# A change to a kernel

A Trainium2 kernel in raw Bass. Each change is traced through the code before it is run; then its result is given, and at the end why.

## The inputs

From the reference program:

~~~python
kernel_name = 'mk_xattn_ffn_d1_seqx_r2_1772a6'
~~~

The reference program's inputs, by name, type and shape:

~~~text
x: float32 [4, 2048, 512]
ctx_1024: float32 [4, 154, 512]
L0_xattn_Wq: float32 [1024, 512]
L0_xattn_Wk: float32 [512, 512]
L0_xattn_Wv: float32 [256, 512]
L0_xattn_Wo: float32 [512, 512]
L0_xattn_lam: float32 []
L0_xattn_g: float32 [512]
L0_ffn_ln1_g: float32 [512]
L0_ffn_ln1_b: float32 [512]
L0_ffn_w1: float32 [2048, 512]
L0_ffn_b1: float32 [2048]
L0_ffn_ln2_g: float32 [2048]
L0_ffn_ln2_b: float32 [2048]
L0_ffn_w2: float32 [512, 2048]
L0_ffn_b2: float32 [512]
~~~

## The kernel

This version passes the check below. Parts that the changes do not touch are left out, as marked.

~~~python
import math
from contextlib import ExitStack
import concourse.bass as bass
from concourse import mybir
F32 = mybir.dt.float32
F16 = mybir.dt.float16
ALU = mybir.AluOpType
ACT = mybir.ActivationFunctionType
AX = mybir.AxisListType
P = 128
D = 512
KD = D // P
BATCH, T, S = 4, 2048, 154
H, KV, DH = 16, 8, 32
HID = 2048
JH = HID // P
TB = 512
TT = TB // P
NBLK = BATCH * T // TB
BLK_PER_BATCH = T // TB
UNITS = 2 * H
KUNITS = 2 * KV
QM = UNITS * DH // P
UPT = P // DH
SR = S - P
SPAD = P + DH
STK = 3 * DH
STKM = STK + 2
# ... lines 29 to 67 left out
PAIR = 2 * UPT
QDMA = 3 * UPT * 16
def key_unit(slot):
    u = UPT * ORDER[slot // UPT] + slot % UPT
# ... lines 72 to 75 left out
def wait(eng, sem, c, per, k):
    if isinstance(c, int) and c * per + k <= 0:
        return
    eng.wait_ge(sem, c * per + k)
# ... lines 80 to 84 left out
def build(nc, x, ctx, wq, wk, wv, wo, lam, g, ln1_g, ln1_b, w1, b1, ln2_g, ln2_b, w2, b2, out):
    x_blk = x.rearrange("b t d -> (b t) d").rearrange("(c s p) d -> c p s d", s=TT, p=P)
    out_blk = out.rearrange("b t d -> (b t) d").rearrange("(c s p) d -> c p s d", s=TT, p=P)
    k_store = nc.dram_tensor("k_store", (STKM, KUNITS, BATCH, SPAD), F16, kind="Internal").ap()
    v_store = nc.dram_tensor("v_store", (BATCH, P, KV * DH + QM // 2 * P), F32, kind="Internal").ap()
    VM = KV * DH
    with ExitStack() as es:
        def sb(name, shape, dt):
            return es.enter_context(nc.sbuf_tensor(name, shape, dt))
        def sem(name):
            return es.enter_context(nc.semaphore(name))
# ... lines 96 to 110 left out
        wqT_hi, wqT_lo = sb("wqT_hi", [P, KD, 2 * H * DH], F16), sb("wqT_lo", [P, KD, 2 * H * DH], F16)
# ... lines 112 to 124 left out
        wabs, wmean = sb("wabs", [P, 2, len(W1_CUTS) - 1], F32), sb("wmean", [P, 2], F32)
        wtotal = sb("wtotal", [P, 2], F32)
        wscale, wstep = sb("wscale", [P, 2], F32), sb("wstep", [P, 2], F32)
        b1ln16 = sb("b1ln16", [P, KD, 2], F16)
        g2_row, out_const = sb("g2_row", [P, D], F32), sb("out_const", [P, D], F32)
        k_att = sb("k_att", [P, KUNITS, SPAD], F16)
        v_att = sb("v_att", [P, VM + QM // 2 * P], F32)
        stack_raw = sb("stack_raw", [P, UNITS * TB // 2], F32)
        stack = stack_raw[:].bitcast(F16).rearrange("p (u t) -> p u t", u=UNITS)
        ctxT = stack_raw[:, 0:KD * BATCH * S].rearrange("p (k b s) -> p k b s", k=KD, b=BATCH)
        o1 = KD * BATCH * S
        wkT = stack_raw[:, o1:o1 + KD * D].rearrange("p (k n) -> p k n", k=KD)
        wvT = stack_raw[:, o1 + KD * D:o1 + KD * (D + VM)].rearrange("p (k n) -> p k n", k=KD)
        o2 = o1 + KD * (D + VM)
        NSTG = 5
        stage = stack_raw[:, o2:o2 + NSTG * D].rearrange("p (n d) -> p n d", n=NSTG)
        ARENA = 2 * 5 * TB + 3 * TT * D + JH * TB - TT * D
        arena = sb("arena", [P, ARENA], F32)
        cut = [0]
        def part(words):
            cut[0] += words
            assert cut[0] <= ARENA
            return arena[:, cut[0] - words:cut[0]]
        probs_raw = part(2 * 5 * TB)
        probs = probs_raw.rearrange("p (b n t) -> p b n t", b=2, n=5)
        x_in = probs_raw[:, 0:TT * D].rearrange("p (s d) -> p s d", s=TT)
        negmax = probs_raw[:, 6 * TB:6 * TB + TT * UNITS].rearrange("p (t u) -> p t u", t=TT)
        negmax16 = probs_raw[:, 6 * TB + TT * UNITS:6 * TB + TT * (UNITS + P // 2)].bitcast(F16).rearrange(
            "p (t e u) -> p t e u", t=TT, u=UNITS)
        def x_split(tt):
            at = 4 * TB + tt * D if tt < 2 else 8 * TB + (tt - 2) * D
            return probs_raw[:, at:at + D].bitcast(F16).rearrange("p (e d) -> p e d", e=2)
        xrows16 = part(KD * TB).bitcast(F16).rearrange("p (e k t) -> p e k t", e=2, k=KD)
        x_res_raw = part(TT * D)
        x_res = x_res_raw.rearrange("p (s d) -> p s d", s=TT)
        gg_raw = part(JH * TB)
        gg16 = gg_raw.bitcast(F16).rearrange("p (j e t) -> p j e t", j=JH, e=2)
        q32 = sb("q32", [P, 2, TB], F32)
        p16 = sb("p16", [P, 2, 2, TB], F16)
        p16_raw = p16[:].rearrange("p a b t -> p (a b t)").bitcast(F32)
        ln2_rows, pick = p16_raw[0:4, 2 * P:2 * P + D], p16_raw[0:4, 0:2 * P].rearrange("p (e n) -> p e n", e=2)
        rows16 = sb("rows16", [P, 2, KD, TB], F16)
        x_in0 = rows16[:].rearrange("p e k t -> p (e k t)").bitcast(F32).rearrange("p (s d) -> p s d", s=TT)
        attn16 = rows16
        q16 = sb("q16", [P, 2, 2, 2, TB], F16)
        q_pair = [q16[:, 0], q16[:, 1]]
        attn_raw = sb("attn_raw", [P, 9 * TB], F32)
        attn = attn_raw[:, 0:2 * TB].rearrange("p (b t) -> p b t", b=2)
        attn_sq = attn_raw[:, 2 * TB:4 * TB].rearrange("p (b t) -> p b t", b=2)
        o_first, l_first, cross_a, cross_b, l_prod = (attn_raw[:, n * TB:(n + 1) * TB] for n in range(4, 9))
        xhat = attn_raw[:, 0:TT * D].rearrange("p (s d) -> p s d", s=TT)
        gelu_t = attn_raw[:, 0:NG * TB].rearrange("p (b t) -> p b t", b=NG)
        gsq_t = attn_raw[:, NG * TB:2 * NG * TB].rearrange("p (b t) -> p b t", b=NG)
        acc = attn_raw[:, 2 * NG * TB:(2 * NG + 2) * TB].rearrange("p (e t) -> p e t", e=2)
        sq_acc = sb("sq_acc", [P, TB], F32)
        negmaxT = sq_acc[0:2 * UNITS, 0:TB // 2].bitcast(F16)
        signs = attn_raw[:, 0:8 * TB].bitcast(F16).rearrange("p (n t) -> p n t", n=16)
        sign_first = g2_row[:].bitcast(F16).rearrange("p (n t) -> p n t", n=2)
        k16 = attn_raw[:, 0:KV * BATCH * SPAD // 2].bitcast(F16).rearrange(
            "p (m e b s) -> p m e b s", m=KUNITS // UPT, e=2, b=BATCH)
        vec_rows = sq_acc[0:NV, 0:P]
        v_new = [attn_raw[:, at:at + 3 * TB // 2] for at in (6 * TB, 15 * TB // 2, 0, 3 * TB // 2)]
        v_first, v_second = attn_raw[:, 6 * TB:], attn_raw[:, 0:3 * TB]
        bias_sums = attn_raw[:, 8 * TB:8 * TB + 4 * JH].rearrange("p (e j) -> p e j", e=2)
        krows = k_att[0:2]
        ln2_16 = sb("ln2_16", [P, 2, 2, JH], F16)
        stats = sb("stats", [P, 2, TT, 6], F32)
        gate = sb("gate", [P, 1], F32)
        table = sb("table", [P, 2], F32)
        mv = sb("mv", [P, 2, TT, 2], F32)
        var = sb("var", [P, 4, TT], F32)
        rstd = sb("rstd", [P, 4, TT], F32)
        rms_scale = sb("rms_scale", [P, TT], F32)
        offset1 = sb("offset1", [P, TT], F32)
        mean_g, meansq_g, var_g = sb("mean_g", [P, TT], F32), sb("meansq_g", [P, TT], F32), sb("var_g", [P, TT], F32)
        scale_g, shift_g = sb("scale_g", [P, TT], F32), sb("shift_g", [P, TT], F32)
        s_ident0, s_ident, s_consts = sem("ident_zero"), sem("ident_ready"), sem("consts_ready")
        s_vec, s_vect, s_vecc = sem("vectors_loaded"), sem("vectors_transposed"), sem("vectors_copied")
        s_w = [sem(f"ffn_weights_loaded{n}") for n in range(W_PIECES)]
        s_stage = [sem(f"stage_loaded{n}") for n in range(NSTG)]
        s_tile, s_tile_hi, s_tile_out = sem("tile_transposed"), sem("tile_hi"), sem("tile_out")
        s_gcol = sem("g_scaled")
        s_kv, s_k_hi, s_k_lo = sem("kv_product"), sem("k_hi"), sem("k_lo")
        s_kst, s_vst = sem("k_stored"), [sem("v_stored0"), sem("v_stored1")]
        s_krst, s_vnew = sem("key_rows_stored"), sem("v_new")
        s_krows, s_v0 = sem("key_rows"), sem("v_cleared")
        s_aabs = sem("abs_summed_by_scalar")
        s_abs, s_abssum, s_scale = sem("abs_summed"), sem("abs_total"), sem("scale_step")
        s_round, s_sign, s_ternT, s_ternC = (sem(n) for n in (
            "weights_rounded", "sign_ready", "ternary_transposed", "ternary_copied"))
        s_w2 = sem("w2_transposed")
        s_b1ln, s_l2, s_pick, s_lnrow, s_lncopy, s_spread, s_bias, s_rows = (sem(n) for n in (
            "b1ln_split", "ln2_split", "pick_ready", "ln2_product", "ln2_copied", "ln2_spread", "bias_ready", "rows_ready"))
        s_xin, s_xres, s_katt, s_vatt = (sem(n) for n in (
            "x_in_loaded", "x_res_loaded", "k_att_loaded", "v_att_loaded"))
        s_st1, s_ag1, s_var1, s_rstd1, s_xhat1 = (sem(n) for n in (
            "ln1_stats", "ln1_aggr", "ln1_var", "ln1_rstd", "ln1_rows"))
        s_off1 = sem("ln1_offsets")
        s_xt, s_xt_hi, s_xt_lo = sem("x_transposed"), sem("x_hi"), sem("x_lo")
        s_xr_hi, s_xr32, s_xr_lo, s_xd = sem("x_rows_hi"), sem("x_rows_f32"), sem("x_rows_lo"), sem("x_rows_transposed")
        s_q, s_q_hi, s_q_lo = sem("q_product"), sem("q_hi"), sem("q_lo")
        s_pair_seen = sem("q_pair_seen")
        s_qst = [sem("even_pair_stacked"), sem("odd_pair_stacked")]
        s_t, s_tmax, s_nmhi, s_nmlo, s_nmt, s_nmc, s_nmst = (sem(n) for n in (
            "row_scores", "row_max", "negmax_hi", "negmax_lo", "negmax_transposed", "negmax_copied", "negmax_stacked"))
        s_s, s_p, s_r_hi, s_r_lo, s_pv, s_ol1, s_o2, s_ol2, s_inv, s_att = (sem(n) for n in (
            "scores", "probs", "rest_probs_hi", "rest_probs_lo", "values_done", "first_copied", "second_values_read", "second_read", "inverse_sum", "attn_ready"))
        s_q32, s_y, s_out, s_diff = sem("q_copied"), sem("ffn_out_read"), sem("out_ready"), sem("attn_unscaled")
        s_att_hi, s_att_lo, s_sq, s_sqsum = sem("attn_hi"), sem("attn_lo"), sem("attn_square"), sem("attn_square_sum")
        s_rms, s_var2, s_rstd2, s_rsc = sem("rms_sum"), sem("rms_var"), sem("rms_rstd"), sem("rms_scaled")
        s_wo, s_mid, s_st2, s_ag2, s_var3, s_rstd3, s_xhat2 = (sem(n) for n in (
            "out_projected", "mid_ready", "ln2_stats", "ln2_aggr", "ln2_var", "ln2_rstd", "ln2_rows"))
        s_ht, s_ht_hi, s_ht_lo = sem("h_transposed"), sem("h_hi"), sem("h_lo")
        s_f1, s_gelu, s_gsq, s_gg_hi, s_gg_lo, s_acc = (sem(n) for n in (
            "hidden", "gelu", "gelu_square", "gelu_hi", "gelu_lo", "gelu_summed"))
        s_f2, s_sums, s_gln, s_rstd4, s_const = (sem(n) for n in (
            "ffn_out", "gelu_sums", "gelu_ln_step", "gelu_rstd", "const_added"))
        s_stored = [sem(f"out_stored{tt}") for tt in range(TT)]
        s_gstep, s_gscaled = sem("gelu_ln_small_step"), sem("gelu_ln_scaled")
        tiles = [(ctx[b, r:r + n, :], n, "ctx", (b, r)) for b in range(BATCH) for r, n in ((0, P), (P, SR))]
        tiles += [(wk[r * P:(r + 1) * P, :], P, "wk", r) for r in range(D // P)]
        tiles += [(wv[r * P:(r + 1) * P, :], P, "wv", r) for r in range(VM // P)]
        tiles += [(wo[r * P:(r + 1) * P, :], P, "wo", r) for r in range(KD)]
        tiles += [(wq[r * P:(r + 1) * P, :], P, "wq", r) for r in range(QM)]
        N_KV_TILES = 2 * BATCH + D // P + VM // P
        KGRP = [(m, pair) for m in range(KUNITS * DH // P) for pair in range(BATCH // 2)]
        NTERN = 2 * JH
        NVEC = len(vec_src) + 2
        T_KEYS, T_VALUES = 2 * BATCH + D // P, N_KV_TILES + 2
        TERN_BANK = (0, 1, 2, 4)
        def x_bank(c, tt):
            return (B_Q, B_O, B_L, B_Q)[tt] if c else tt
        VEC_AT = N_KV_TILES - 3
        def keys_beside(n):
            return [g for g in range(len(KGRP)) if T_KEYS + g // 2 == n]
        def values_beside(n):
            return [b for b in range(BATCH) if T_VALUES + b == n]
        def ternary_bank(n):
            return TERN_BANK[n % 4]
        def ternary_out(n):
            if n < JH:
                r = W1_ORDER[n]
                return w1T[:, :, r * P:(r + 1) * P], ps[:, ternary_bank(n), :].rearrange("p (k r) -> p k r", k=KD)
            q, r = divmod(n - JH, KD)
            return w2T[:, KD * q:KD * q + KD, r * P:(r + 1) * P], None
        def w1_region(r0, r1):
            if r1 <= 10:
                return arena[:, r0 * D:r1 * D]
            if r1 <= 14:
                return x_res_raw[:, (r0 - 10) * D:(r1 - 10) * D]
            return p16_raw[:, (r0 - 14) * D:(r1 - 14) * D]
        def weight_piece(g):
            n1 = len(W1_CUTS) - 1
            if g < n1:
                r0, r1 = W1_CUTS[g], W1_CUTS[g + 1]
                dst = w1_region(r0, r1)
                return dst, dst.rearrange("p (r d) -> p r d", d=D), w1.rearrange("(r p) d -> p r d", p=P)[:, r0:r1, :], (0, g)
            r = g - n1
            dst = gg_raw[:, r * HID:(r + 1) * HID]
            return dst, dst, w2.rearrange("(r p) h -> r p h", p=P)[r], (1, r)
        def natural(n):
            if n < JH:
                return w1_region(W1_ORDER[n], W1_ORDER[n] + 1), 0
            q, r = divmod(n - JH, KD)
            return gg_raw[:, r * HID + q * D:r * HID + (q + 1) * D], 1
        def sign_tile(n):
            if n < JH:
                return signs[:, (n + 8) % 16]
            return natural(n - 2)[0].bitcast(F16)[:, 0:D] if n >= JH + 2 else sign_first[:, n - JH]
# ... lines 294 to 305 stand in the diff
                        sp.wait_ge(s_tile, n - NSTG + 1)
                    sp.dma_start(stage[0:rows, n % NSTG, :], src).then_inc(s_stage[n % NSTG], 16)
                    if n == VEC_AT:
                        for at, (src, n_rows) in zip(vec_at, vec_src):
                            sp.dma_start(vec_rows[at:at + n_rows, :], src.rearrange("(k p) -> k p", p=P)).then_inc(s_vec, 16)
                        sp.dma_start(neglam[:], lam.rearrange("(a b) -> a b", a=1).broadcast_to([P, 1])).then_inc(s_vec, 16)
                        sp.dma_start(out_const[:], b2.rearrange("(a d) -> a d", a=1).broadcast_to([P, D])).then_inc(s_vec, 16)
                    if n == N_KV_TILES - 1:
                        load_x_in(0)
# ... lines 315 to 330 stand in the diff
                    sp.wait_ge(s_vst[half], 16 * BATCH // 2)
                load_keys(0)
                load_values(0)
            def load_keys(b):
                if b:
                    wait(sp, s_s, b * BLK_PER_BATCH, 2 * QM, 0)
                sp.dma_start(k_att[0:STKM], k_store[:, :, b, :]).then_inc(s_katt, 16)
            def load_values(b):
                if b:
                    wait(sp, s_pv, b * BLK_PER_BATCH, QM, 0)
                sp.dma_start(v_att[:], v_store[b]).then_inc(s_vatt, 16)
            def load_x_in(c):
                if c <= 2:
                    wait(sp, s_xt, c, TT, 0)
                else:
                    wait(sp, s_xr_lo, c - 2, TT, 0)
                if c >= 2:
                    wait(sp, s_pv, c - 1, QM, 0)
                sp.dma_start(x_in if c >= 2 else x_in0, x_blk[c]).then_inc(s_xin, 16)
            def transpose_ternary(n):
                sp.wait_ge(s_sign, n + 1)
                sp.dma_start_transpose(ternary_out(n)[0], sign_tile(n)).then_inc(s_w2, 16)
            def load_x_res(c, tt):
                if c:
                    wait(sp, s_stored[tt], c, 16, 0)
                sp.dma_start(x_res[:, tt, :], x_blk[c][:, tt, :]).then_inc(s_xres, 16)
            def stack_queries(c, p, before):
                wait(sp, s_q_lo, c, QM, 2 * p + 2)
                if before is not None:
                    sp.sem_inc(s_pair_seen, 1)
                    wait(sp, s_s, before, 2 * QM, 4 * p + 4)
                for i in range(UPT):
                    slots = stack[:, PAIR * p:PAIR * (p + 1), :].rearrange("p (n i) t -> p n i t", n=2)
                    for c3, e in enumerate((0, 1, 0)):
                        sp.dma_start(slots[DH * c3:DH * c3 + DH, :, i, :],
                                     q_pair[p % 2][DH * i:DH * i + DH, :, e, :]).then_inc(s_qst[p % 2], 16)
            def transpose_rows(c):
                wait(sp, s_q, c - 1, QM, QM)
                for tt in range(TT):
                    wait(sp, s_xr_lo, c - 2, TT, tt + 1)
                    sp.dma_start_transpose(xrows16[:, :, :, tt * P:(tt + 1) * P].rearrange("p e k t -> p (e k) t"),
                                           x_split(tt).rearrange("p e d -> p (e d)")).then_inc(s_xd, 16)
            def stack_maxima(c):
                wait(sp, s_nmc, c, 1, 1)
                for e in range(2):
                    sp.dma_start(stack[STK + e:STK + e + 1, :, :],
                                 negmaxT[UNITS * e:UNITS * (e + 1), :]).then_inc(s_nmst, 16)
            def store(c, tt):
                wait(sp, s_out, c, TT, tt + 1)
                sp.dma_start(out_blk[c][:, tt, :], x_res[:, tt, :]).then_inc(s_stored[tt], 16)
            def iteration(i):
                if i:
                    store(i - 1, 0)
                    for tt in range(1, TT):
                        store(i - 1, tt)
                        load_x_res(i, tt - 1)
                    load_x_res(i, TT - 1)
                if i == 0:
                    for p, (n0, n1) in enumerate(((0, 9), (9, 12))):
                        for n in range(n0, n1):
                            transpose_ternary(JH + n)
                        stack_queries(1, p, 0)
                if i + 1 < NBLK and (i + 1) % BLK_PER_BATCH == 0:
                    load_keys((i + 1) // BLK_PER_BATCH)
                if i + 2 < NBLK:
                    load_x_in(i + 2)
                if i == 0:
                    for n in range(12, JH):
                        transpose_ternary(JH + n)
                if i + 1 < NBLK and (i + 1) % BLK_PER_BATCH == 0:
                    load_values((i + 1) // BLK_PER_BATCH)
                if i + 1 < NBLK:
                    for p in range(0 if i else QATT // 2, QM // 2):
                        stack_queries(i + 1, p, i)
                    if i + 2 < NBLK:
                        transpose_rows(i + 2)
                    stack_maxima(i + 1)
            setup()
            for p in range(QM // 2):
                stack_queries(0, p, None)
                if p == 0:
                    load_x_in(1)
            sp.wait_ge(s_sign, JH - 2)
            for tt in range(TT):
                load_x_res(0, tt)
            stack_maxima(0)
            for i in range(NBLK):
                iteration(i)
            for tt in range(TT):
                store(NBLK - 1, tt)
            for tt in range(TT):
# ... lines 422 to 427 stand in the diff
                pool.affine_select(out=ident[:], in_=ident[:], compare_op=ALU.not_equal, fill=1.0, base=0,
# ... lines 429 to 434 stand in the diff
            def power_half(c, n):
                cols = slice(n * TT // 2, (n + 1) * TT // 2)
                wait(pool, s_var3, c, 2, n + 1)
                pool.tensor_tensor(rstd[:, 2, cols], var[:, 2, cols], neghalf[:, cols], ALU.pow).then_inc(s_rstd3, 1)
            def q_lo(c, n):
                wait(pool, s_q_hi, c, QM, n + 1)
                pair = q_pair[n // 2 % 2]
                pool.tensor_tensor(pair[:, n % 2, 1, :], q32[:, n % 2, :], pair[:, n % 2, 0, :],
                                   ALU.subtract).then_inc(s_q_lo, 1)
            def sum_squares(c, mp):
                if mp == 0:
                    return
                wait(pool, s_sq, c, KD, mp + 1)
                if mp == 1:
                    wait(pool, s_rms, c, 1, 0)
                    pool.tensor_tensor(sq_acc[:], attn_sq[:, 0, :], attn_sq[:, 1, :], ALU.add).then_inc(s_sqsum, 1)
                else:
                    wait(pool, s_sqsum, c, KD - 1, mp - 1)
                    pool.tensor_tensor(sq_acc[:], sq_acc[:], attn_sq[:, mp % 2, :], ALU.add).then_inc(s_sqsum, 1)
            def add_constant(c, tts):
                wait(pool, s_xhat2, c, TT, TT)
                if c == 0:
                    pool.wait_ge(s_rows, 2)
                for tt in tts:
                    pool.tensor_tensor(x_res[:, tt, :], x_res[:, tt, :], out_const[:], ALU.add).then_inc(s_const, 1)
            def sum_gelu(c, j):
                wait(pool, s_gsq, c, JH, j + 1)
                if j == 1:
                    wait(pool, s_sums, c, 1, 0)
                    wait(pool, s_ol2, c, KD, KD)
                    for e, src in ((0, gelu_t), (1, gsq_t)):
                        ins = pool.tensor_tensor(acc[:, e, :], src[:, 0, :], src[:, 1, :], ALU.add)
                else:
                    wait(pool, s_acc, c, JH - 1, j - 1)
                    for e, src in ((0, gelu_t), (1, gsq_t)):
                        ins = pool.tensor_tensor(acc[:, e, :], acc[:, e, :], src[:, j % NG, :], ALU.add)
                ins.then_inc(s_acc, 1)
            def iteration(i):
                ahead, ahead2 = i < NBLK - 1, i < NBLK - 2
                for what, n in ATTEND if i else FIRST:
                    if what == "r":
                        power(0, s_var1, s_rstd1, n)
                    elif what == "g" and i:
                        add_constant(i - 1, range(TT))
                        power(3, s_gln, s_rstd4, i - 1)
                    elif what == "a":
                        sum_squares(i, n)
                    elif what == "q" and ahead:
                        q_lo(i + 1, n)
                power(1, s_var2, s_rstd2, i)
                power_half(i, 0)
                if ahead:
                    q_lo(i + 1, QATT)
                power_half(i, 1)
                wait(pool, s_xhat2, i, TT, TT)
                if ahead2:
                    power(0, s_var1, s_rstd1, i + 2)
                if ahead:
                    for n in range(QATT + 1, QM):
                        q_lo(i + 1, n)
                for j in range(JH):
                    if j:
# ... lines 497 to 502 stand in the diff
            for i in range(NBLK):
                iteration(i)
            add_constant(NBLK - 1, range(TT))
            power(3, s_gln, s_rstd4, NBLK - 1)
        @block.scalar
        def _(act):
            def setup():
                act.wait_ge(s_consts, 1)
                for n, (_, rows, kind, at) in enumerate(tiles):
                    act.wait_ge(s_tile, n + 1)
                    bank = ps[:, n % 4, :].rearrange("p (k r) -> p k r", k=KD)
                    if kind == "ctx":
                        b, r = at
                        act.copy(ctxT[:, :, b, r:r + rows], bank[:, :, 0:rows]).then_inc(s_tile_hi, 1)
                    elif kind in ("wk", "wv"):
                        dst = wkT if kind == "wk" else wvT
                        act.copy(dst[:, :, at * P:(at + 1) * P], bank).then_inc(s_tile_hi, 1)
                    elif kind == "wq":
                        act.mul(wqT_hi[:, :, at * P:(at + 1) * P], bank, WSCALE).then_inc(s_tile_hi, 1)
                    else:
                        act.wait_ge(s_gcol, 1)
                        for k in range(KD):
                            ins = act.activation(woT_hi[:, k, at * P:(at + 1) * P], bank[:, k, :], ACT.Identity,
                                                 scale=g_col[:, k:k + 1])
                        ins.then_inc(s_tile_hi, 1)
                    for g in keys_beside(n):
                        m, pair = KGRP[g]
                        act.wait_ge(s_kv, g + 1)
                        if g == 0:
                            act.wait_ge(s_v0, 1)
                        src = ps[:, 4 + g % 2, 0:2 * S].rearrange("p (b s) -> p b s", b=2)
                        act.copy(k16[:, m, 0, 2 * pair:2 * pair + 2, 0:S], src).then_inc(s_k_hi, 1)
                    if n in SUMS_BY_ACT:
                        weight_sum(n)
            def weight_sum(n):
                g = SUMS_BY_ACT[n]
                src, _, _, (w, col) = weight_piece(g)
                words = W1_CUTS[g + 1] * D - W1_CUTS[g] * D if w == 0 else HID
                act.wait_ge(s_w[g], 16)
                done = sum(at < n for at in SUMS_BY_ACT)
                if done:
                    act.wait_ge(s_aabs, done)
                abs_out = q16[:, 0].rearrange("p a b t -> p (a b t)")[:, 0:words]
                if n not in range(len(tiles)):
                    act.wait_ge(s_kst, 16 * 3 * KUNITS // UPT)
                    abs_out = attn_raw[:, 4 * TB:6 * TB].bitcast(F16)
                act.activation(abs_out, src, ACT.Abs, accum_out=wabs[:, w, col:col + 1]).then_inc(s_aabs, 1)
            def x_hi(c, tts=range(TT)):
                for tt in tts:
                    wait(act, s_xt, c, TT, tt + 1)
                    act.copy(xrows16[:, 0, :, tt * P:(tt + 1) * P],
                             ps[:, x_bank(c, tt), :].rearrange("p (k t) -> p k t", k=KD)).then_inc(s_xt_hi, 1)
            def q_hi(c, n):
                p = n // 2
                wait(act, s_q, c, QM, n + 1)
                if n >= 2:
                    wait(act, s_q_lo, c, QM, n - 1)
                if n % 2 == 0:
                    wait(act, s_qst[p % 2], c, QDMA * QM // 4, QDMA * (p // 2))
                act.mul(q32[:, n % 2, :], ps[:, query_bank(c, n), :], 1.0 / WSCALE).then_inc(s_q32, 1)
                wait(act, s_q32, c, QM, n + 1)
                act.copy(q_pair[p % 2][:, n % 2, 0, :], q32[:, n % 2, :]).then_inc(s_q_hi, 1)
            def copy_first(c, gi):
                if gi % 2:
                    return
                wait(act, s_pv, c, QM, gi + 1)
                wait(act, s_ol2, c, KD, gi // 2)
                if gi == 0:
                    wait(act, s_sums, c, 1, 0)
                act.copy(o_first, ps[:, B_O, :])
                act.copy(l_first, ps[:, B_L, :]).then_inc(s_ol1, 1)
            def exponentials(c, gi):
                buf = gi % 2
                wait(act, s_s, c, 2 * QM, 2 * gi + 1)
                if gi == 0 and 0 < c < NBLK - 1:
                    wait_rows(act, s_xt, s_xd, c + 1)
                if gi >= 2:
                    wait(act, s_pv, c, QM, gi - 1)
                act.activation(probs[:, buf, 0:2, :], ps[:, 0:2, :], ACT.Exp).then_inc(s_p, 1)
                wait(act, s_s, c, 2 * QM, 2 * gi + 2)
                act.activation(probs[:, buf, 2:5, :], ps[:, 2:5, :], ACT.Exp).then_inc(s_p, 1)
                wait(act, s_p, c, 2 * QM, 2 * gi + 2)
                act.mul(p16[:, buf, 0, :], probs[:, buf, 4, :], PSCALE).then_inc(s_r_hi, 1)
            def attn_hi(c, mp):
                wait(act, s_att, c, KD, mp + 1)
                if c == 0 and mp == 0:
                    act.wait_ge(s_xt, 2 * TT)
                act.mul(attn16[:, 0, mp, :], attn[:, mp % 2, :], ASCALE / OSCALE).then_inc(s_att_hi, 1)
                if mp == 1:
                    wait(act, s_rms, c, 1, 0)
                elif mp >= 2:
                    wait(act, s_sqsum, c, KD - 1, mp - 1)
                act.activation(attn_sq[:, mp % 2, :], attn[:, mp % 2, :], ACT.Square,
                               scale=1.0 / OSCALE).then_inc(s_sq, 1)
            def h_hi(c):
                wait(act, s_ht, c, 1, 1)
                for k in range(KD):
                    act.activation(rows16[:, 0, k, :], ps[:, B_H + k, :], ACT.Identity,
                                   scale=g1_col[:, k:k + 1]).then_inc(s_ht_hi, 1)
            def gelu(c, j):
                wait(act, s_f1, c, JH, j + 1)
                if j == 0:
                    wait(act, s_f2, c, TT, 0)
                if j >= NG:
                    wait(act, s_acc, c, JH - 1, max(1, j - NG))
                    wait(act, s_gg_lo, c, JH, j - NG + 1)
                act.activation(gelu_t[:, j % NG, :], ps[:, B_H + j % 2, :], ACT.Gelu, bias=bias1[:, j:j + 1],
                               scale=wstep[:, 0:1]).then_inc(s_gelu, 1)
                wait(act, s_gelu, c, JH, j + 1)
                act.activation(gg16[:, j, 0, :], gelu_t[:, j % NG, :], ACT.Identity,
                               scale=g2_col[:, j:j + 1]).then_inc(s_gg_hi, 1)
                act.activation(gsq_t[:, j % NG, :], gelu_t[:, j % NG, :], ACT.Square).then_inc(s_gsq, 1)
            def ternary_sign(n):
                src, _ = natural(n)
                act.wait_ge(s_round, n + 1)
                if n == 0:
                    act.wait_ge(s_kst, 16 * 3 * KUNITS // UPT)
                elif n in (4, 7):
                    act.wait_ge(s_vst[n // 7], 16)
                elif n == 8:
                    act.wait_ge(s_vst[0], 32)
                    act.wait_ge(s_vst[1], 32)
                elif n >= JH + 2:
                    act.wait_ge(s_sign, n - 1)
                act.activation(sign_tile(n), src, ACT.Sign, bias=rounder[:, 0:1]).then_inc(s_sign, 1)
            def ternary_copy(n):
                for ahead in range(SIGNS_AHEAD) if n == 0 else ():
                    ternary_sign(ahead)
                if n + SIGNS_AHEAD < JH:
                    ternary_sign(n + SIGNS_AHEAD)
                act.wait_ge(s_ternT, n + 1)
                dst, src = ternary_out(n)
                act.copy(dst, src).then_inc(s_ternC, 1)
            def ln1_rows(c, tts):
                wait(act, s_off1, c - 2, 1, 1)
                for tt in tts:
                    act.activation(x_in[:, tt, :], x_in[:, tt, :], ACT.Identity, bias=offset1[:, tt:tt + 1],
                                   scale=rstd[:, 0, tt:tt + 1]).then_inc(s_xr32, 1)
            def x_rows_hi(c, tts):
                for tt in tts:
                    wait(act, s_xr32, c - 2, TT, tt + 1)
                    act.copy(x_split(tt)[:, 0, :], x_in[:, tt, :]).then_inc(s_xr_hi, 1)
            def load_table(function):
                act.activation(table[:, 1:2], table[:, 0:1], function)
            def iteration(i):
                ahead, ahead2 = i < NBLK - 1, i < NBLK - 2
                for what, n in ATTEND if i else FIRST:
                    if what == "s":
                        exponentials(i, n)
                    elif what == "v":
                        copy_first(i, n)
                    elif what == "a":
                        attn_hi(i, n)
                    elif what == "w":
                        ternary_sign(JH + n)
                    elif what == "x":
                        x_hi(n)
                    elif what == "q" and ahead:
                        q_hi(i + 1, n)
                load_table(ACT.Gelu)
                if ahead:
                    for n in range(QATT, QEARLY):
                        q_hi(i + 1, n)
                h_hi(i)
                if ahead:
                    for n in range(QEARLY, QM):
                        q_hi(i + 1, n)
                for j in range(JH):
                    gelu(i, j)
                    if ahead2 and j in LN1_ROWS_AT:
                        ln1_rows(i + 2, LN1_ROWS_AT[j])
                    if ahead2 and j in X_HI_AT:
                        x_rows_hi(i + 2, X_HI_AT[j])
                load_table(ACT.Exp)
            setup()
            for what, n in ACT_PROLOGUE:
                if what == "t":
                    ternary_copy(n)
                elif what == "a":
                    weight_sum(JH * 2)
                elif what == "x":
                    x_hi(n)
                elif what == "q":
                    q_hi(0, n)
            for i in range(NBLK):
                iteration(i)
        @block.vector
        def _(dve):
            def vector_columns():
                dve.wait_ge(s_vec, 16 * NVEC)
                dve.wait_ge(s_vect, 1)
                dve.tensor_copy(vec_cols[:], ps[:, 7, 0:NV]).then_inc(s_vecc, 1)
                dve.wait_ge(s_vecc, 1)
                dve.tensor_scalar(g_col, g_col, WSCALE, None, ALU.mult)
                dve.tensor_scalar(neglam[:], neglam[:], -1.0, None, ALU.mult).then_inc(s_gcol, 1)
            def setup():
                dve.memset(ones[:], 1.0)
                dve.memset(ones_rest[:], 0.0)
                dve.memset(krows, MSCALE)
                dve.memset(k16.rearrange("p m e b s -> p (m e b) s")[:, :, S:SPAD], 0.0)
                dve.memset(table[:], 0.0)
                dve.memset(rounder[:], -ROUNDER)
                dve.memset(wabs[:], 0.0)
                dve.memset(v_first, 0.0).then_inc(s_v0, 1)
                dve.wait_ge(s_v0, 1)
                for i in range(UPT):
                    dve.memset(ones_rest[DH * i:DH * i + SR, DH * i:DH * i + DH], 1.0 / PSCALE)
                dve.memset(krows[:, :, S:SPAD], 0.0).then_inc(s_krows, 2)
                dve.wait_ge(s_ident, 2)
                dve.tensor_copy(ident16[:], ident[:]).then_inc(s_consts, 1)
                for n, (_, rows, kind, at) in enumerate(tiles):
                    bank = ps[:, n % 4, :].rearrange("p (k r) -> p k r", k=KD)
                    if n == N_KV_TILES - 1:
# ... lines 716 to 728 left out
                    for g in keys_beside(n):
# ... lines 730 to 732 left out
                        dve.tensor_tensor(k16[:, m, 1, 2 * pair:2 * pair + 2, 0:S], src,
                                          k16[:, m, 0, 2 * pair:2 * pair + 2, 0:S], ALU.subtract).then_inc(s_k_lo, 1)
                    if n in SUMS_BY_DVE:
                        weight_sum(n)
                    if n == N_KV_TILES + 2:
                        ln1_stats(0)
                    if n == N_KV_TILES + 3:
                        ln1_rows(0)
                    for b in values_beside(n):
                        dve.wait_ge(s_kv, len(KGRP) + b + 1)
                        if b == 2:
                            dve.wait_ge(s_kst, 16 * 3 * KUNITS // UPT)
# ... lines 745 to 747 left out
                        dve.tensor_scalar(v_new[b][:, 0:VM], bank[:, 0:VM], OSCALE, None, ALU.mult).then_inc(s_vnew, 1)
                        for e in range(2):
                            if e:
                                dve.wait_ge(s_vnew, 9 * b + 5)
                            for i in range(UPT):
                                rows = slice(DH * i, DH * i + SR)
                                src = bank[rows, VM:2 * VM].rearrange("p (m e d) -> p m e d", e=2, d=DH)[:, :, i // 2, :]
                                hi, lo = (v_new[b][rows, VM:].bitcast(F16).rearrange(
                                    "p (h m e d) -> p h m e d", h=2, e=UPT, d=DH)[:, h, :, i, :] for h in range(2))
                                if e == 0:
                                    dve.tensor_scalar(hi, src, VSCALE, None, ALU.mult).then_inc(s_vnew, 1)
                                else:
                                    dve.scalar_tensor_tensor(lo, src, VSCALE, hi, ALU.mult, ALU.subtract).then_inc(s_vnew, 1)
# ... lines 761 to 765 left out
            def weight_scales():
# ... lines 767 to 787 left out
                dve.wait_ge(s_kst, 16 * 3 * KUNITS // UPT)
# ... lines 789 to 895 left out
            def mid_rows(c, ahead2):
# ... lines 897 to 905 left out
                def mid(half):
                    for tt in (2 * half, 2 * half + 1):
# ... lines 908 to 910 left out
                def variances(half):
                    tts = slice(2 * half, 2 * half + 2)
                    for tt in (2 * half, 2 * half + 1):
                        wait(dve, s_mid, c, TT, tt + 1)
                        dve.bn_stats(stats[:, 1, tt, :], x_res[:, tt, :]).then_inc(s_st2, 1)
                    wait(dve, s_st2, c, TT, 2 * half + 2)
                    dve.memset(gate[:], 0.0)
                    for tt in (2 * half, 2 * half + 1):
                        ins = dve.bn_aggr(mv[:, 1, tt, :], stats[:, 1, tt, :])
                    ins.then_inc(s_ag2, 1)
                    wait(dve, s_ag2, c, 2, half + 1)
# ... lines 922 to 1039 left out
        def _(pe):
            def setup():
                pe.wait_ge(s_ident, 2)
                for n, (_, rows, kind, at) in enumerate(tiles):
                    pe.wait_ge(s_stage[n % NSTG], 16 * (n // NSTG + 1))
# ... lines 1045 to 1049 left out
                    for k in range(KD):
                        ins = pe.transpose(ps[:, n % 4, k * P:k * P + rows], stage[0:rows, n % NSTG, k * P:(k + 1) * P],
                                           ident[0:rows, 0:rows])
                    ins.then_inc(s_tile, 1)
                    if n == N_KV_TILES - 1:
                        pe.wait_ge(s_vec, 16 * NVEC)
                        pe.transpose(ps[:, 7, 0:NV], vec_rows, ident[0:NV, 0:NV]).then_inc(s_vect, 1)
                    for g in keys_beside(n):
                        m, pair = KGRP[g]
                        if g == 0:
                            pe.wait_ge(s_tile_hi, T_KEYS)
                        if g >= 2:
                            pe.wait_ge(s_k_lo, g - 1)
# ... lines 1063 to 1066 left out
                    for b in values_beside(n):
                        if b == 0:
                            pe.wait_ge(s_tile_hi, N_KV_TILES)
                            pe.wait_ge(s_vecc, 1)
                        if b >= 2:
                            pe.wait_ge(s_vnew, 9 * (b - 1))
# ... lines 1073 to 1075 left out
                        for k in range(KD):
                            for i in range(UPT):
                                ins = pe.matmul(bank[DH * i:DH * i + SR, VM:2 * VM], ctxT[:, k, b, P:S], wvT[:, k, :],
# ... lines 1079 to 1081 left out
                pe.wait_ge(s_vnew, 9 * BATCH)
                pe.wait_ge(s_tile_hi, len(tiles))
                pe.wait_ge(s_tile_out, sum(t[2] in ("wq", "wo") for t in tiles))
                pe.wait_ge(s_k_lo, len(KGRP))
# ... lines 1086 to 1124 left out
            def split_product(dst, w_hi, w_lo, r_hi, r_lo, first, last):
                pe.matmul(dst, w_hi, r_hi, start=first, stop=False)
                pe.matmul(dst, w_hi, r_lo, start=False, stop=False)
                return pe.matmul(dst, w_lo, r_hi, start=False, stop=last)
# ... lines 1129 to 1160 left out
            def row_scores(c, tb):
# ... lines 1162 to 1170 left out
                for w, u in enumerate(range(u0, u1)):
                    ins = pe.matmul(ps[:, row_bank(c, tb), w * S:(w + 1) * S], stack[0:STK, u, tt * P:(tt + 1) * P],
                                    k_att[0:STK, key_unit(u), 0:S], start=True, stop=True)
# ... lines 1174 to 1180 left out
            def scores(c, gi):
# ... lines 1182 to 1192 left out
                for i in range(UPT):
                    u = UPT * gi + i
                    ins = pe.matmul(ps[:, i, :], k_att[0:STKM, key_unit(u), 0:P], stack[0:STKM, u, :], start=True, stop=True)
                    if i == 1:
                        ins.then_inc(s_s, 1)
                for i in range(UPT):
                    u = UPT * gi + i
                    ins = pe.matmul(ps[DH * i:DH * i + DH, B_SREST, :], k_att[0:STKM, key_unit(u), P:SPAD],
                                    stack[0:STKM, u, :], start=True, stop=True)
                ins.then_inc(s_s, 1)
            def values(c, gi):
# ... lines 1204 to 1214 left out
                for i in range(UPT):
                    kv = (UPT * m + i) // (H // KV)
                    pe.matmul(ps[DH * i:DH * i + DH, b_o, :], v_att[:, kv * DH:(kv + 1) * DH], probs[:, buf, i, :],
# ... lines 1218 to 1222 left out
                for i in range(UPT):
                    pe.matmul(ps[DH * i:DH * i + DH, b_l, :], ones[:, 0:DH], probs[:, buf, i, :], start=True, stop=False)
# ... lines 1225 to 1277 left out
            def ffn_step(c, j, banks):
                wait(pe, s_gg_lo, c, JH, j + 1)
                for tt, bank in enumerate(banks):
# ... lines 1281 to 1372 left out
def kernel(**inputs):
# ... lines 1374 to 1384 left out
    out = nc.dram_tensor("out", (BATCH, T, D), F32, kind="ExternalOutput").ap()
    build(nc, *args, out)
    return run_bass_kernel_spmd(nc, [arrays], core_ids=[0]).results[0]["out"]
~~~

## The check

Each version is built for the chip and then run in the instruction-level simulator with its race detector on. The run must end, and the outputs must be finite and agree with the reference within bounds. A version can fail by a data race, a semaphore race, a deadlock, NaN or inf, wrong values, a read of memory that it has not written, or a refusal by the build. The simulator fills memory that was never written with NaN and refuses most reads of bytes that still belong to an earlier tile.

## Change 1, to the kernel above

~~~diff
--- before.py
+++ after.py
@@ -294,12 +294,6 @@
         block = es.enter_context(nc.Block())
         @block.sync
         def _(sp):
-            def store_keys(m):
-                sp.wait_ge(s_k_lo, 2 * m + 2)
-                for c3, e in enumerate((0, 0, 1)):
-                    dst = k_store[DH * c3:DH * c3 + DH, UPT * m:UPT * m + UPT, :, :]
-                    sp.dma_start(dst.rearrange("d u b s -> u d (b s)"), k16[:, m, e, :, :].rearrange(
-                        "p b s -> p (b s)")).then_inc(s_kst, 16)
             def setup():
                 for n, (src, rows, _, _) in enumerate(tiles):
                     if n >= NSTG:
@@ -315,16 +309,6 @@
                     for piece in LOADS_AT.get(n, ()):
                         _, dst, src, _ = weight_piece(piece)
                         sp.dma_start(dst, src).then_inc(s_w[piece], 16)
-                    if n == N_KV_TILES:
-                        sp.wait_ge(s_krows, 2)
-                        for b in range(BATCH):
-                            sp.dma_start(k_store[STK:STKM, :, b, :], krows).then_inc(s_krst, 16)
-                    if 0 <= n - T_KEYS - NSTG < KUNITS // UPT:
-                        store_keys(n - T_KEYS - NSTG)
-                    b = n - T_VALUES - NSTG
-                    if 0 <= b < BATCH:
-                        sp.wait_ge(s_vnew, 9 * b + 9)
-                        sp.dma_start(v_store[b], v_new[b]).then_inc(s_vst[b % 2], 16)
                 sp.wait_ge(s_krst, 16 * BATCH)
                 sp.wait_ge(s_kst, 16 * 3 * KUNITS // UPT)
                 for half in range(2):
@@ -422,6 +406,12 @@
                 sp.wait_ge(s_stored[tt], NBLK * 16)
         @block.gpsimd
         def _(pool):
+            def store_keys(m):
+                pool.wait_ge(s_k_lo, 2 * m + 2)
+                for c3, e in enumerate((0, 0, 1)):
+                    dst = k_store[DH * c3:DH * c3 + DH, UPT * m:UPT * m + UPT, :, :]
+                    pool.dma_start(dst.rearrange("d u b s -> u d (b s)"), k16[:, m, e, :, :].rearrange(
+                        "p b s -> p (b s)")).then_inc(s_kst, 16)
             def setup():
                 pool.memset(ident[:], 0.0).then_inc(s_ident0, 1)
                 pool.wait_ge(s_ident0, 1)
@@ -429,6 +419,14 @@
                                    pattern=[[-1, P]], channel_multiplier=1).then_inc(s_ident, 1)
                 pool.memset(neghalf[:], -0.5).then_inc(s_ident, 1)
                 pool.wait_ge(s_ident, 2)
+                pool.wait_ge(s_krows, 2)
+                for b in range(BATCH):
+                    pool.dma_start(k_store[STK:STKM, :, b, :], krows).then_inc(s_krst, 16)
+                for m in range(KUNITS // UPT):
+                    store_keys(m)
+            def store_values(b):
+                pool.wait_ge(s_vnew, 9 * b + 9)
+                pool.dma_start(v_store[b], v_new[b]).then_inc(s_vst[b % 2], 16)
             def power(slot, ready, done, c):
                 wait(pool, ready, c, 1, 1)
                 pool.tensor_tensor(rstd[:, slot, :], var[:, slot, :], neghalf[:], ALU.pow).then_inc(done, 1)
@@ -497,6 +495,8 @@
                         sum_gelu(i, j)
             setup()
             power(0, s_var1, s_rstd1, 0)
+            for b in range(BATCH):
+                store_values(b)
             for what, n in POOL_PROLOGUE:
                 if what == "q":
                     q_lo(0, n)
~~~

### Trace

1. The hunks in order.
 - Hunk 1 removes `store_keys` from `sp` (`s_k_lo`, `k16`, `k_store`, `s_kst`).
 - Hunk 2 removes from the `sp` tile loop the `krows` stores (`s_krows`, `s_krst`), the `store_keys` calls, and the `v_new[b]` stores (`s_vnew`, `s_vst`).
 - Hunk 3 defines `store_keys` on `pool`.
 - Hunk 4 puts four `krows` stores and four `store_keys` calls at the end of the pool's `setup`, and defines `store_values`.
 - Hunk 5 calls `store_values(0..3)` after `power(0, s_var1, s_rstd1, 0)` and before `POOL_PROLOGUE`.
 - No tile shape or PSUM bank changes. Twenty DMAs change issuing engine.

2. Constants. `QM` = 32*32/128 = 8, `KUNITS` = 16, `UPT` = 4, `VM` = 256, `SPAD` = 160, `STKM` = 98. `N_KV_TILES` = 8+4+2 = 14, `T_KEYS` = 12, `T_VALUES` = 16, and `len(tiles)` = 14+4+8 = 26. The old loop stored `krows` at n = 14, keys at n = 17..20 and values at n = 21..24, all below 26. Totals are unchanged: `s_krst` 64, `s_kst` 12*16 = 192, and each `s_vst` 32.

3. Does the pool block before something that DVE needs? DVE waits `s_ident` 2, and both pool increments precede the new `pool.wait_ge(s_krows, 2)`. DVE adds 2 to `s_krows` before its own `s_ident` wait. That closes.

4. Does `store_keys(3)` ahead of `power` form a cycle? It waits `s_k_lo >= 8`. `keys_beside(n)` gives g = 0,1 at n = 12, 2,3 at 13, 4,5 at 14, and 6,7 at 15, so DVE reaches 8 during n = 15. `ln1_stats(0)` comes at n = 16 and `ln1_rows(0)` at n = 17. `x_in0` is loaded by `sp` at n = 13. The pool therefore reaches `power` without needing anything from n = 16 or later except `s_var1`. The bodies of the ln1 functions are left out. No printed wait gives a cycle.

5. First, middle and last value stores. b = 0 waits `s_vnew >= 9`, b = 2 waits 27, and b = 3 waits 36. DVE adds 1+4+4 = 9 per b at n = 16..19. Before b = 2 DVE waits `s_kst >= 192`, since `v_new[2]` starts at word 0 of `attn_raw`, inside `k16` (8*4*160/2 = 2560 words). All twelve key DMAs were issued before `power`, so this wait depends only on their completion. The prologue now starts after `s_vnew` 36, and `q_lo(0, n)` belongs after the value phase. Some prologue lines are left out, but no printed DVE step up to n = 19 asks for them.

6. Which waits left `sp` with the removed blocks? They are `s_krows`, `s_k_lo` and `s_vnew`. Later `sp` writes in the loop go to `stage` (guarded by `s_tile`) and virgin weight regions in `arena`, `x_res_raw`, `p16_raw` and `gg_raw`. None overlaps `k16` or `v_new`, which lie in `attn_raw`. `load_keys(0)` overwrites `k_att` only after `sp.wait_ge(s_krst, 16 * BATCH)` and the `s_kst` wait. `load_values(0)` follows `sp.wait_ge(s_vst[half], 16 * BATCH // 2)`.

7. `stack_queries(0, ...)` overwrites `ctxT`, `wkT` and `wvT`, which share `stack_raw`. Is PE finished with them? `s_vst[1] >= 32` requires the b = 3 store, which follows `pool.wait_ge(s_vnew, 9 * b + 9)` = 36, itself after the PE products. The ordering is carried through the pool and closes.

8. Can another DMA's increments meet `s_vst[0] >= 16`? ACT waits that before sign 4, which lands at slot (4+8)%16 = 12, word 12*256 = 3072 = 6*TB, the start of `v_new[0]`. Stores 0 and 2 both increment `s_vst[0]` and may be in flight together. The Trainium skill's page "DMA: Bandwidth & Descriptors" warns that early increments of one can fill the other's count. In the old order `sp` issued store 0 at n = 21 and store 2 at n = 23 with no completion wait printed between them. The exposure is therefore the same in kind, on one queue as before. It is a real chip-level hazard that the move does not create, and whether the detector separates the two queue kinds cannot be read here.

9. Contents of the sources. `krows` is set to `MSCALE` and its pad cleared before `s_krows`. The `k16` low part subtracts the high part, and the pool waits for the low part as `sp` did. The DVE lines that wait on the high part are left out. `v_new` counts are unchanged. No operand lies in PSUM and no dtype is converted: F16 to F16 and F32 to F32.

10. Shapes. A key store moves 128 rows of 4*160*2 = 1280 bytes to a destination viewed as [4, 32, 640]. A value store moves 128 rows of 768*4 = 3072 bytes, and a `krows` store 2*16 rows of 320 bytes. Each is small in descriptors, and partitions stay in dim 0 on the SBUF side.

11. What does the pool queue need that `sp` did not? The same page states that SWDGE descriptors are written to rings in an SBUF carveout, while HWDGE has no SBUF ring. No printed pool line before the change issues a DMA. "SBUF — State Buffer" puts the carveout at 16 KiB of 224, leaving about 208 KiB = 212992 bytes.

12. Is that carveout still present? Bytes per partition from printed declarations:
 - `wqT_hi` and `wqT_lo` 16384; `g2_row` and `out_const` 4096, running 20480.
 - `k_att` 5120 and `v_att` 3072, running 28672.
 - `stack_raw` 32768, running 61440.
 - `arena` (5120+6144+8192-2048 = 17408 words) 69632, running 131072.
 - `q32` 4096 and `p16` 4096, running 139264.
 - `rows16` 8192 and `q16` 8192, running 155648.
 - `attn_raw` 18432 and `sq_acc` 2048, running 176128.

13. The left-out declarations are constrained by use. `w2T` is the 2-byte target of a DMA transpose with 16*512 elements: 16384, running 192512. `w1T` has 4*2048 elements, 16384 if 2-byte, running 208896. `woT_hi` with a matching low half is 8192, running 217088 bytes. Identity, ones and small statistics come on top. This exceeds 212992 by at least 4096 bytes and stays under 229376.

14. So the version that builds very probably has a carveout smaller than 16 KiB, set where `nc` is made, and those lines are left out. That costs nothing while every DMA leaves from `sp`. After the change, `pool.dma_start` needs the ring. With none, or one too small for a 128-row transfer, the build has nowhere to place the descriptors. The size kept is not printed, and `w1T` as a 1-byte type would bring the sum to 208896, back under 208 KiB before the small tensors. The fault is therefore likely and unproved.

15. Weighing. Ordering, counts and data all close; the riskiest new ordering, the `stack_raw` overwrite, is held by `s_vst` behind `s_vnew` 36. The shared count on `s_vst[0]` is no worse than before. What remains is the first use of the software queue in a kernel whose SBUF appears to have consumed the ring space. A refusal at build would come before any run-time effect. The forecast leans to that refusal, with a pass close behind if enough ring space was kept.

Verdict before the run: the build refuses it (chance of passing: 42 in 100).

### Result

The version failed with a semaphore race.

~~~text
SemaphoreRace: Activation (I-3402) waits for semaphore $128 v_stored0 >= 16, which can be met by Pool (I-1627) (incremented it to 16) and also by Pool (I-1631) (incremented it to 32): on hardware the wait may pass after either.
~~~

## Trying a fix

Step 8 found it: Activation's `v_stored0 >= 16` can be met by Pool's store 0 (to 16) or store 2 (to 32). `store_values` must make each later store wait for its predecessor; `s_vst[1]` has the same slip with stores 1 and 3.

~~~diff
--- before.py
+++ after.py
@@ -427,4 +427,6 @@
             def store_values(b):
                 pool.wait_ge(s_vnew, 9 * b + 9)
+                if b >= 2:
+                    pool.wait_ge(s_vst[b % 2], 16)
                 pool.dma_start(v_store[b], v_new[b]).then_inc(s_vst[b % 2], 16)
             def power(slot, ready, done, c):
~~~

Stores 2 and 3 are issued only after all 16 increments of stores 0 and 1, so their increments follow those that ACT's waits for 16 count. The new waits need only DMAs already issued, so no cycle arises, and the totals stay 32. The `s_kst` and `s_krst` waits printed ask for full totals. The remaining risk is a left-out line that relied on `sp` ordering, or a second fault hidden by this message. Chance of passing: 85 in 100.

The patched version passed the check.

The run confirms that Pool's waits for 16 before stores 2 and 3 end the reported race; it was not run on a chip. The patch cures the fault on both semaphores, though no run tested `v_stored1` alone. The overlap of stores 0 and 2, and of 1 and 3, is given up. "must make each later store wait" is false: a semaphore per `b`, with ACT's and SP's waits matched, also serves.

## Why change 1 failed

By the Trainium skill's page "DMA: Bandwidth & Descriptors", in-flight DMAs that share a semaphore can fill each other's count. Before the change, SP issued tile 25's 16-engine load after all four stores. ACT setup waits `s_tile` 26, and increments land after their engine's earlier writes, so the count was 32; that the checker models this is likely. On a chip, sign 4 could overwrite `v_new[0]` while store 0 reads it (not run).

The trace in hindsight. Step 8 found the right wait and the right two stores, then judged "The exposure is therefore the same in kind, on one queue as before" and called it a hazard "that the move does not create". Both are false, and so is step 15's "no worse than before". It looked for a completion wait between the two stores and did not ask what ACT had already observed before sign 4. The lines `pe.wait_ge(s_stage[n % NSTG], ...)` and `act.wait_ge(s_tile, n + 1)` carry that knowledge. Step 6 asked which waits left SP and whether later SP writes overlap the stores' sources, but not what order those later SP loads carried to other engines.

Steps 11 to 15 forecast a build refusal from a partial SBUF sum. The message names Pool increments in a program that was built, and the patched version still issues these DMAs from Pool, so that forecast was wrong. The sums in step 12 recount correctly; the inference from them did not hold. Step 15's "Ordering, counts and data all close" is false for `s_vst`.

To carry over. When DMAs that share a semaphore move to another queue, check each partial-count wait for what the waiter had already learned from later DMAs on the old queue. Where a waiter needs one store alone, and nothing orders that wait after both stores' increments or before the later store's, give each store its own semaphore, or make the later store wait for the earlier one's full count.
